# A change to a kernel

A Trainium2 kernel in Tile for eight cores. Each change is traced through the code before it is run; then its result is given, and at the end why.

## The inputs

From the reference program:

~~~python
kernel_name = 'mk_rec_standalone_d1_rec_r8_3d0e9f'
_drawn_inputs = setup_float32
def setup_float32(seed: int=0):
    np.random.seed(seed)
    _w = jnp.asarray
    def _rec_inputs():
        import jax
        import jax.numpy as jnp
        _rk = jax.random.key(0)
        r_inputs = -0.000520686 + 1.00062 * jax.random.normal(jax.random.fold_in(_rk, 1), (512, 256), jnp.float32)
        return r_inputs
    r_inputs = _rec_inputs()
    def _L0_rec_setup():
        import jax, jax.numpy as jnp
        import numpy as np
        NUM_FIELDS = 32
        EMBED_DIM = 64
        CIN_UNITS = [128, 128, 128]
        BATCH = 1024
        key = jax.random.key(0)
        ks = jax.random.split(key, 9)
        inputs = jax.random.normal(ks[0], (BATCH, NUM_FIELDS * EMBED_DIM), dtype=jnp.float32)
        W1 = jax.random.normal(ks[1], (CIN_UNITS[0], NUM_FIELDS * NUM_FIELDS), dtype=jnp.float32) * 0.02
        b1 = jax.random.normal(ks[2], (CIN_UNITS[0],), dtype=jnp.float32) * 0.02
        W2 = jax.random.normal(ks[3], (CIN_UNITS[1], NUM_FIELDS * CIN_UNITS[0]), dtype=jnp.float32) * 0.02
        b2 = jax.random.normal(ks[4], (CIN_UNITS[1],), dtype=jnp.float32) * 0.02
        W3 = jax.random.normal(ks[5], (CIN_UNITS[2], NUM_FIELDS * CIN_UNITS[1]), dtype=jnp.float32) * 0.02
        b3 = jax.random.normal(ks[6], (CIN_UNITS[2],), dtype=jnp.float32) * 0.02
        fc_W = jax.random.normal(ks[7], (1, sum(CIN_UNITS)), dtype=jnp.float32) * 0.02
        fc_b = jax.random.normal(ks[8], (1,), dtype=jnp.float32) * 0.02
        return {'inputs': inputs, 'W1': W1, 'b1': b1, 'W2': W2, 'b2': b2, 'W3': W3, 'b3': b3, 'fc_W': fc_W, 'fc_b': fc_b}
    _L0_rec_all = _L0_rec_setup()
    _L0_rec_in = {k: v for k, v in _L0_rec_all.items() if k in ('W1', 'b1', 'W2', 'b2', 'W3', 'b3', 'fc_W', 'fc_b')}
    del _L0_rec_all
    return {'r_inputs': r_inputs, 'L0_rec_W1': _L0_rec_in['W1'], 'L0_rec_b1': _L0_rec_in['b1'], 'L0_rec_W2': _L0_rec_in['W2'], 'L0_rec_b2': _L0_rec_in['b2'], 'L0_rec_W3': _L0_rec_in['W3'], 'L0_rec_b3': _L0_rec_in['b3'], 'L0_rec_fc_W': _L0_rec_in['fc_W'], 'L0_rec_fc_b': _L0_rec_in['fc_b']}
def setup_float32(seed=0):
    import zlib
    import numpy as np
    out = dict(_drawn_inputs(seed))
    spreads = {}
    factors = {}
    for name, (base, spread) in spreads.items():
        noise = np.random.default_rng([zlib.crc32(name.encode()), seed]).standard_normal(out[name].shape)
        drawn = base * np.exp(spread * noise) if base else spread * noise
        out[name] = jnp.asarray(drawn.astype(out[name].dtype))
    for name, factor in factors.items():
        out[name] = (out[name] * factor).astype(out[name].dtype)
    return out
def setup_inputs():
    return {k: jnp.asarray(v).astype(jnp.bfloat16) for k, v in setup_float32(0).items()}
~~~

## The kernel

This version passes the check below.

~~~python
import struct
from concourse import mybir
BF = mybir.dt.bfloat16
F32 = mybir.dt.float32
ALU = mybir.AluOpType
ACTF = mybir.ActivationFunctionType
ENG = mybir.EngineType
GROUPS = [list(range(8))]
ONE_PAIR = struct.unpack("f", struct.pack("I", 0x3F803F80))[0]
def input_shard_spec():
    m = ("core_a", "core_b", "hbm")
    return {
        "r_inputs": (m, None),
        "L0_rec_W1": (None, m),
        "L0_rec_W2": (None, m),
        "L0_rec_W3": (None, m),
    }
def kernel(tc, ins, outs):
    nc = tc.nc
    x, w1, w2, w3 = (ins[k] for k in ("r_inputs", "L0_rec_W1", "L0_rec_W2", "L0_rec_W3"))
    fcw, fcb = ins["L0_rec_fc_W"], ins["L0_rec_fc_b"]
    b1, b2, b3 = ins["L0_rec_b1"], ins["L0_rec_b2"], ins["L0_rec_b3"]
    with (
        tc.sbuf_pool(name="sb", bufs=1) as sb,
        tc.psum_pool(name="psA", bufs=4) as psA,
        tc.psum_pool(name="ps", bufs=1) as ps,
        nc.allow_non_contiguous_dma(reason="small vectors"),
        tc.manual_schedule(engines={ENG.PE, ENG.DVE, ENG.Activation, ENG.SP, ENG.Pool}),
    ):
        w3s = sb.tile([128, 4, 128], BF, name="w3s")
        w2s = sb.tile([128, 4, 128], BF, name="w2s")
        w1s = sb.tile([128, 128], BF, name="w1s")
        B = sb.tile([128, 512], BF, name="B")
        ones = sb.tile([128, 128], BF, name="ones")
        idn_t = sb.tile([128, 128], BF, name="idn_t")
        E = sb.tile([128, 6, 4, 32], BF, name="E")
        ad = [sb.tile([128, 512], BF, name=f"a{t}") for t in (6, 7)]
        fcc = sb.tile([128, 3], BF, name="fcc")
        b1b = sb.tile([128, 128], BF, name="b1b")
        b2c = sb.tile([128, 1], BF, name="b2c")
        b3c = sb.tile([128, 1], BF, name="b3c")
        X0e = sb.tile([128, 512], BF, name="X0e")
        LB = sb.tile([128, 129], BF, name="LB")
        dm = sb.tile([128, 512], BF, name="dm")
        x1 = sb.tile([128, 4, 129], F32, name="x1")
        sel = sb.tile([128, 2], F32, name="sel")
        v3m = sb.tile([128, 4], BF, name="v3m")
        v3t = sb.tile([128, 8, 4], BF, name="v3t")
        w1m = sb.tile([128, 128], BF, name="w1m")
        w1t = sb.tile([128, 8, 128], BF, name="w1t")
        cm = sb.tile([128, 256], BF, name="cm")
        C = sb.tile([128, 8, 128], BF, name="C")
        fcbb = sb.tile([2, 1], BF, name="fcbb")
        fcbf = sb.tile([2, 1], F32, name="fcbf")
        ym = sb.tile([2, 4], BF, name="ym")
        ya = sb.tile([2, 8, 4], BF, name="ya")
        ysum = sb.tile([128, 4], F32, name="ysum")
        junk = sb.tile([128, 4, 129], BF, name="junk")
        idn = idn_t[:]
        xv = x.rearrange("(b h4) (hh d) -> (h4 hh) b d", b=8, hh=4)
        nc.gpsimd.dma_start(out=fcc[:], in_=fcw.rearrange("a (j p) -> p (a j)", p=128))
        nc.sync.dma_start(out=X0e[0:32, :].rearrange("p (b d) -> p b d", b=8), in_=xv)
        nc.sync.dma_start(out=w3s[:].rearrange("p a b -> p (a b)"), in_=w3[:, :])
        nc.sync.dma_start(out=w1s[:], in_=w1[:, :])
        nc.sync.dma_start(out=w2s[:].rearrange("p a b -> p (a b)"), in_=w2[:, :])
        nc.vector.memset(ones[:].bitcast(F32), ONE_PAIR)
        nc.gpsimd.affine_select(out=idn, in_=ones[:], pattern=[[-1, 128]], compare_op=ALU.is_equal,
                                fill=0.0, base=0, channel_multiplier=1)
        nc.gpsimd.dma_start(out=b2c[:], in_=b2.rearrange("(p a) -> p a", a=1))
        nc.gpsimd.dma_start(out=b3c[:], in_=b3.rearrange("(p a) -> p a", a=1))
        nc.vector.memset(dm[:], 0.0)
        nc.scalar.activation(junk[0:1, 0, 0:1], dm[0:1, 0:1], ACTF.Copy)
        nc.vector.memset(LB[:], 0.0)
        nc.sync.dma_start(out=b1b[:], in_=b1.rearrange("(a p) -> a p", a=1).to_broadcast([128, 128]))
        for t, a in ((6, ad[0]), (7, ad[1])):
            nc.sync.dma_start(out=a[:], in_=X0e[4 * t:4 * t + 4, :].unsqueeze(1).to_broadcast([4, 32, 512]))
            if t == 6:
                nc.sync.dma_start(out=LB[32:33, 0:128], in_=fcw[0:1, 0:128])
                nc.sync.dma_start(out=fcbb[:], in_=fcb.rearrange("(p a) -> p a", a=1).to_broadcast([2, 1]))
        nc.vector.memset(x1[:, :, 128:129], 1.0)
        nc.vector.memset(sel[:], 0.0)
        nc.vector.memset(sel[0:64, 0:1], 1.0)
        nc.vector.memset(sel[64:128, 1:2], 1.0)
        nc.vector.memset(X0e[32:64, :].bitcast(F32), ONE_PAIR)
        nc.vector.memset(X0e[64:128, :].bitcast(F32), ONE_PAIR)
        nc.vector.tensor_copy(E[:, 0:4].rearrange("p t h g -> p (t h) g"),
                              idn[:, 0:16].unsqueeze(2).to_broadcast([128, 16, 32]))
        nc.scalar.activation(E[:, 4:6].rearrange("p t h g -> p (t h) g"),
                             idn[:, 16:24].unsqueeze(2).to_broadcast([128, 8, 32]), ACTF.Copy)
        x1ps = ps.tile([128, 4, 128], F32, name="x1ps")
        misc = ps.tile([128, 64], F32, name="misc")
        cps = ps.tile([128, 256], F32, name="cps")
        wps = ps.tile([128, 128], BF, name="w")
        def warm(n, cols=512):
            for _ in range(n):
                nc.tensor.matmul(x1ps[:].rearrange("p a b -> p (a b)")[:, 0:cols], dm[:, 0:128], dm[:, 0:cols],
                                 start=True, stop=True)
        with tc.collective(replica_groups=GROUPS, sems=5,
                           shared_outs=[v3t[:], w1t[:], C[:], LB[0:32, 0:128], ya[:]]) as cc:
            sv, sw, sc, sl, sy = cc.sems
            XX = [sb.tile([128, 512], BF, name=f"xx{t}") for t in range(8)]
            def rep(t):
                A = psA.tile([128, 512], F32, name="A")
                nc.tensor.matmul(A[:], E[:, t].rearrange("p a b -> p (a b)"), X0e[:], start=True, stop=True)
                return A
            def copy_a(t, A):
                a = sb.tile([128, 512], BF, name=f"a{t}")
                nc.scalar.activation(a[:], A[:], ACTF.Copy)
                return a
            def square(t, a, eng=None):
                (eng or nc.vector).tensor_mul(XX[t][:], a[:], B[:])
            warm(3)
            nc.tensor.matmul(x1ps[:].rearrange("p a b -> p (a b)"), dm[:, 0:128], dm[:], start=True, stop=False)
            A0 = rep(0)
            A1 = rep(1)
            nc.vector.tensor_copy(B[0:32, :], X0e[0:32, :])
            nc.scalar.activation(B[64:96, :], X0e[0:32, :], ACTF.Copy)
            nc.vector.tensor_copy(B[32:64, :], X0e[0:32, :])
            nc.vector.tensor_copy(B[96:128, :], X0e[0:32, :])
            for i in range(4):
                nc.tensor.matmul(misc[:, i:i + 1], w3s[:, i, :], fcc[:, 2:3], start=True, stop=True)
            nc.scalar.activation(v3m[:], misc[:, 0:4], ACTF.Copy)
            iv = cc.remote_dma_broadcast_einops(v3t[:], v3m[:], remote_sem=sv, repeat="R p f -> S p R f")
            cc.wait_inc(sv, iv, acquire=[v3t[:]])
            V3 = v3t[:].rearrange("p r f -> p (r f)")
            nc.tensor.transpose(wps[:], w1s[:], idn)
            nc.scalar.activation(w1m[:], wps[:], ACTF.Copy)
            iw = cc.remote_dma_broadcast_einops(w1t[:], w1m[:], remote_sem=sw, repeat="R p f -> S p R f")
            cc.wait_inc(sw, iw, acquire=[w1t[:]])
            square(0, A0)
            A2 = rep(2)
            A3 = rep(3)
            square(1, A1)
            a2 = copy_a(2, A2)
            a3 = copy_a(3, A3)
            square(2, a2)
            A4 = rep(4)
            for i in range(4):
                nc.tensor.matmul(cps[32 * i:32 * i + 32, 0:128], V3, w2s[:, i, :], start=True, stop=True,
                                 tile_position=(0, 32 * i))
            for i in range(4):
                nc.tensor.matmul(cps[32 * i:32 * i + 32, 128:256], fcc[:, 1:2].to_broadcast([128, 32]), w2s[:, i, :],
                                 start=True, stop=True, tile_position=(0, 32 * i))
            nc.tensor.matmul(misc[0:32, 8:9], V3, b2c[:], start=True, stop=True)
            nc.tensor.matmul(misc[32:33, 8:9], fcc[:, 1:2], b2c[:], start=True, stop=False)
            nc.tensor.matmul(misc[32:33, 8:9], fcc[:, 2:3], b3c[:], start=False, stop=True)
            nc.scalar.activation(cm[:], cps[:], ACTF.Copy)
            ic = cc.remote_dma_broadcast_einops(C[:], cm[:, 0:128], remote_sem=sc, repeat="R p f -> S p R f")
            cc.wait_inc(sc, ic, acquire=[C[:]])
            il = cc.remote_dma_broadcast_einops(LB[0:32, 0:128], cm[0:128:32, 128:256], remote_sem=sl,
                                                repeat="R h m -> S (R h) m")
            cc.wait_inc(sl, il, acquire=[LB[0:32, 0:128]])
            A5 = rep(5)
            nc.gpsimd.tensor_mul(XX[6][:], ad[0][:], B[:])
            square(4, A4)
            a5 = copy_a(5, A5)
            square(3, a3)
            square(5, a5)
            square(7, ad[1])
            nc.scalar.activation(LB[0:33, 128:129], misc[0:33, 8:9], ACTF.Copy)
            blk = [slice(128 * k, 128 * k + 128) for k in range(4)]
            for t in (0, 1, 2, 4, 3, 5, 7, 6):
                for k in range(4):
                    nc.tensor.matmul(x1ps[:, k], XX[t][:, blk[k]], w1t[:, t], start=False, stop=t == 6 and k == 3)
            nc.vector.tensor_add(x1[:, :, 0:128], x1ps[:], b1b[:].unsqueeze(1).to_broadcast([128, 4, 128]))
            dps = [psA.tile([128, 129], F32, name="A") for _ in range(4)]
            for k in range(4):
                nc.tensor.matmul(dps[k][:], X0e[:, blk[k]], LB[:, 0:129], start=True, stop=False)
                for t in range(8):
                    nc.tensor.matmul(dps[k][:, 0:128], XX[t][:, blk[k]], C[:, t], start=False, stop=t == 7)
                nc.vector.scalar_tensor_tensor(junk[:, k], dps[k][:], 1.0, x1[:, k], ALU.mult, ALU.mult,
                                               accum_out=ysum[:, k:k + 1])
            nc.vector.tensor_copy(fcbf[:], fcbb[:])
            nc.tensor.matmul(misc[0:2, 32:36], sel[:], ysum[:], start=True, stop=True)
            nc.vector.tensor_scalar(ym[:], misc[0:2, 32:36], fcbf[:], None, ALU.add)
            iy = cc.remote_dma_broadcast_einops(ya[:], ym[:], remote_sem=sy, repeat="R p f -> S p R f")
            cc.wait_inc(sy, iy, acquire=[ya[:]])
        nc.sync.dma_start(out=outs[0].rearrange("(r k i) a -> i (r k a)", r=8, k=4),
                          in_=ya[:].rearrange("p r k -> p (r k)"))
~~~

## The check

Each version is built for the chip and then run in the instruction-level simulator with its race detector on. The run must end, and the outputs must be finite and agree with the reference within bounds. A version can fail by a data race, a semaphore race, a deadlock, NaN or inf, wrong values, a read of memory that it has not written, or a refusal by the build. The simulator fills memory that was never written with NaN and refuses most reads of bytes that still belong to an earlier tile. Tile gives a tile its slot at its first write; tiles of one tag take their slots in the order in which the code first writes them, while other ready work may be reordered; a deadlock over slots is found when the kernel is built.

## Change 1, to the kernel above

~~~diff
--- before.py
+++ after.py
@@ -22,7 +22,7 @@
     b1, b2, b3 = ins["L0_rec_b1"], ins["L0_rec_b2"], ins["L0_rec_b3"]
     with (
         tc.sbuf_pool(name="sb", bufs=1) as sb,
-        tc.psum_pool(name="psA", bufs=4) as psA,
+        tc.psum_pool(name="psA", bufs=5) as psA,
         tc.psum_pool(name="ps", bufs=1) as ps,
         nc.allow_non_contiguous_dma(reason="small vectors"),
         tc.manual_schedule(engines={ENG.PE, ENG.DVE, ENG.Activation, ENG.SP, ENG.Pool}),
@@ -33,7 +33,12 @@
         B = sb.tile([128, 512], BF, name="B")
         ones = sb.tile([128, 128], BF, name="ones")
         idn_t = sb.tile([128, 128], BF, name="idn_t")
-        E = sb.tile([128, 6, 4, 32], BF, name="E")
+        E = sb.tile([128, 2, 4, 32], BF, name="E")
+        EW = sb.tile([128, 4, 32], BF, name="EW")
+        X0p = sb.tile([128, 512], BF, name="X0p")
+        yb = sb.tile([128, 4, 32], F32, name="yb")
+        yt0 = sb.tile([128, 65], F32, name="yt0")
+        yt1 = sb.tile([128, 2, 33], F32, name="yt1")
         ad = [sb.tile([128, 512], BF, name=f"a{t}") for t in (6, 7)]
         fcc = sb.tile([128, 3], BF, name="fcc")
         b1b = sb.tile([128, 128], BF, name="b1b")
@@ -43,18 +48,15 @@
         LB = sb.tile([128, 129], BF, name="LB")
         dm = sb.tile([128, 512], BF, name="dm")
         x1 = sb.tile([128, 4, 129], F32, name="x1")
-        sel = sb.tile([128, 2], F32, name="sel")
         v3m = sb.tile([128, 4], BF, name="v3m")
         v3t = sb.tile([128, 8, 4], BF, name="v3t")
         w1m = sb.tile([128, 128], BF, name="w1m")
         w1t = sb.tile([128, 8, 128], BF, name="w1t")
         cm = sb.tile([128, 256], BF, name="cm")
         C = sb.tile([128, 8, 128], BF, name="C")
-        fcbb = sb.tile([2, 1], BF, name="fcbb")
-        fcbf = sb.tile([2, 1], F32, name="fcbf")
-        ym = sb.tile([2, 4], BF, name="ym")
-        ya = sb.tile([2, 8, 4], BF, name="ya")
-        ysum = sb.tile([128, 4], F32, name="ysum")
+        fcbb = sb.tile([128, 1], BF, name="fcbb")
+        ym = sb.tile([128, 2], BF, name="ym")
+        ya = sb.tile([4, 8, 2], BF, name="ya")
         junk = sb.tile([128, 4, 129], BF, name="junk")
         idn = idn_t[:]
         xv = x.rearrange("(b h4) (hh d) -> (h4 hh) b d", b=8, hh=4)
@@ -73,24 +75,27 @@
         nc.vector.memset(LB[:], 0.0)
         nc.sync.dma_start(out=b1b[:], in_=b1.rearrange("(a p) -> a p", a=1).to_broadcast([128, 128]))
         for t, a in ((6, ad[0]), (7, ad[1])):
-            nc.sync.dma_start(out=a[:], in_=X0e[4 * t:4 * t + 4, :].unsqueeze(1).to_broadcast([4, 32, 512]))
+            nc.sync.dma_start(out=a[:], in_=B[4 * t:4 * t + 4, :].unsqueeze(1).to_broadcast([4, 32, 512]))
             if t == 6:
                 nc.sync.dma_start(out=LB[32:33, 0:128], in_=fcw[0:1, 0:128])
-                nc.sync.dma_start(out=fcbb[:], in_=fcb.rearrange("(p a) -> p a", a=1).to_broadcast([2, 1]))
+                nc.sync.dma_start(out=fcbb[:], in_=fcb.rearrange("(p a) -> p a", a=1).to_broadcast([128, 1]))
         nc.vector.memset(x1[:, :, 128:129], 1.0)
-        nc.vector.memset(sel[:], 0.0)
-        nc.vector.memset(sel[0:64, 0:1], 1.0)
-        nc.vector.memset(sel[64:128, 1:2], 1.0)
+        nc.vector.memset(yb[:], 0.0)
         nc.vector.memset(X0e[32:64, :].bitcast(F32), ONE_PAIR)
         nc.vector.memset(X0e[64:128, :].bitcast(F32), ONE_PAIR)
-        nc.vector.tensor_copy(E[:, 0:4].rearrange("p t h g -> p (t h) g"),
-                              idn[:, 0:16].unsqueeze(2).to_broadcast([128, 16, 32]))
-        nc.scalar.activation(E[:, 4:6].rearrange("p t h g -> p (t h) g"),
-                             idn[:, 16:24].unsqueeze(2).to_broadcast([128, 8, 32]), ACTF.Copy)
+        nc.vector.tensor_copy(E[:].rearrange("p t h g -> p (t h) g"),
+                              idn[:, 0:8].unsqueeze(2).to_broadcast([128, 8, 32]))
+        for t in range(2, 6):
+            r = 32 * (t % 4)
+            src = idn_t[r:r + 32, r + 4 * t:r + 4 * t + 4].unsqueeze(2).to_broadcast([32, 4, 32])
+            if t < 4:
+                nc.vector.tensor_copy(EW[r:r + 32], src)
+            else:
+                nc.scalar.activation(EW[r:r + 32], src, ACTF.Copy)
         x1ps = ps.tile([128, 4, 128], F32, name="x1ps")
         misc = ps.tile([128, 64], F32, name="misc")
-        cps = ps.tile([128, 256], F32, name="cps")
-        wps = ps.tile([128, 128], BF, name="w")
+        cw = ps.tile([128, 320], F32, name="cw")
+        cps, wps = cw[:, 0:256], cw[:, 256:320].bitcast(BF)
         def warm(n, cols=512):
             for _ in range(n):
                 nc.tensor.matmul(x1ps[:].rearrange("p a b -> p (a b)")[:, 0:cols], dm[:, 0:128], dm[:, 0:cols],
@@ -99,42 +104,52 @@
                            shared_outs=[v3t[:], w1t[:], C[:], LB[0:32, 0:128], ya[:]]) as cc:
             sv, sw, sc, sl, sy = cc.sems
             XX = [sb.tile([128, 512], BF, name=f"xx{t}") for t in range(8)]
+            x0n = X0e[:].rearrange("p (b u d) -> p u b d", b=8, u=2)
             def rep(t):
                 A = psA.tile([128, 512], F32, name="A")
-                nc.tensor.matmul(A[:], E[:, t].rearrange("p a b -> p (a b)"), X0e[:], start=True, stop=True)
+                nc.tensor.matmul(A[:], E[:, t].rearrange("p a b -> p (a b)"), x0n, start=True, stop=True)
                 return A
+            def rep32(t):
+                r = 32 * (t % 4)
+                A = psA.tile([128, 512], F32, name="A")
+                nc.tensor.matmul(A[:], EW[r:r + 32].rearrange("p a b -> p (a b)"), B[r:r + 32, :], start=True, stop=True)
+                return A
+            def permuted(out):
+                return out.rearrange("p (u b d) -> p u b d", b=8, u=2)
             def copy_a(t, A):
                 a = sb.tile([128, 512], BF, name=f"a{t}")
                 nc.scalar.activation(a[:], A[:], ACTF.Copy)
                 return a
             def square(t, a, eng=None):
                 (eng or nc.vector).tensor_mul(XX[t][:], a[:], B[:])
-            warm(3)
+            warm(2, 128)
+            warm(2)
             nc.tensor.matmul(x1ps[:].rearrange("p a b -> p (a b)"), dm[:, 0:128], dm[:], start=True, stop=False)
             A0 = rep(0)
             A1 = rep(1)
-            nc.vector.tensor_copy(B[0:32, :], X0e[0:32, :])
-            nc.scalar.activation(B[64:96, :], X0e[0:32, :], ACTF.Copy)
-            nc.vector.tensor_copy(B[32:64, :], X0e[0:32, :])
-            nc.vector.tensor_copy(B[96:128, :], X0e[0:32, :])
+            nc.vector.tensor_copy(permuted(B[0:32, :]), x0n[0:32])
+            nc.scalar.activation(permuted(B[64:96, :]), x0n[0:32], ACTF.Copy)
+            nc.vector.tensor_copy(permuted(B[32:64, :]), x0n[0:32])
+            nc.vector.tensor_copy(permuted(B[96:128, :]), x0n[0:32])
             for i in range(4):
                 nc.tensor.matmul(misc[:, i:i + 1], w3s[:, i, :], fcc[:, 2:3], start=True, stop=True)
             nc.scalar.activation(v3m[:], misc[:, 0:4], ACTF.Copy)
             iv = cc.remote_dma_broadcast_einops(v3t[:], v3m[:], remote_sem=sv, repeat="R p f -> S p R f")
             cc.wait_inc(sv, iv, acquire=[v3t[:]])
             V3 = v3t[:].rearrange("p r f -> p (r f)")
-            nc.tensor.transpose(wps[:], w1s[:], idn)
-            nc.scalar.activation(w1m[:], wps[:], ACTF.Copy)
+            nc.tensor.transpose(wps, w1s[:], idn)
+            nc.scalar.activation(w1m[:], wps, ACTF.Copy)
             iw = cc.remote_dma_broadcast_einops(w1t[:], w1m[:], remote_sem=sw, repeat="R p f -> S p R f")
             cc.wait_inc(sw, iw, acquire=[w1t[:]])
             square(0, A0)
-            A2 = rep(2)
-            A3 = rep(3)
+            A2, A3, A4, A5 = rep32(2), rep32(3), rep32(4), rep32(5)
             square(1, A1)
             a2 = copy_a(2, A2)
-            a3 = copy_a(3, A3)
+            square(3, A3)
             square(2, a2)
-            A4 = rep(4)
+            a4 = copy_a(4, A4)
+            nc.gpsimd.memset(X0p[:].bitcast(F32), ONE_PAIR)
+            nc.gpsimd.tensor_copy(X0p[0:32, :], B[0:32, :])
             for i in range(4):
                 nc.tensor.matmul(cps[32 * i:32 * i + 32, 0:128], V3, w2s[:, i, :], start=True, stop=True,
                                  tile_position=(0, 32 * i))
@@ -144,36 +159,46 @@
             nc.tensor.matmul(misc[0:32, 8:9], V3, b2c[:], start=True, stop=True)
             nc.tensor.matmul(misc[32:33, 8:9], fcc[:, 1:2], b2c[:], start=True, stop=False)
             nc.tensor.matmul(misc[32:33, 8:9], fcc[:, 2:3], b3c[:], start=False, stop=True)
-            nc.scalar.activation(cm[:], cps[:], ACTF.Copy)
+            nc.scalar.activation(cm[:], cps, ACTF.Copy)
             ic = cc.remote_dma_broadcast_einops(C[:], cm[:, 0:128], remote_sem=sc, repeat="R p f -> S p R f")
             cc.wait_inc(sc, ic, acquire=[C[:]])
             il = cc.remote_dma_broadcast_einops(LB[0:32, 0:128], cm[0:128:32, 128:256], remote_sem=sl,
                                                 repeat="R h m -> S (R h) m")
             cc.wait_inc(sl, il, acquire=[LB[0:32, 0:128]])
-            A5 = rep(5)
-            nc.gpsimd.tensor_mul(XX[6][:], ad[0][:], B[:])
-            square(4, A4)
             a5 = copy_a(5, A5)
-            square(3, a3)
+            square(6, ad[0])
+            square(4, a4)
             square(5, a5)
             square(7, ad[1])
             nc.scalar.activation(LB[0:33, 128:129], misc[0:33, 8:9], ACTF.Copy)
             blk = [slice(128 * k, 128 * k + 128) for k in range(4)]
-            for t in (0, 1, 2, 4, 3, 5, 7, 6):
+            for t in (0, 1, 3, 2, 6, 4, 5, 7):
                 for k in range(4):
-                    nc.tensor.matmul(x1ps[:, k], XX[t][:, blk[k]], w1t[:, t], start=False, stop=t == 6 and k == 3)
+                    nc.tensor.matmul(x1ps[:, k], XX[t][:, blk[k]], w1t[:, t], start=False, stop=t == 7 and k == 3)
             nc.vector.tensor_add(x1[:, :, 0:128], x1ps[:], b1b[:].unsqueeze(1).to_broadcast([128, 4, 128]))
             dps = [psA.tile([128, 129], F32, name="A") for _ in range(4)]
             for k in range(4):
-                nc.tensor.matmul(dps[k][:], X0e[:, blk[k]], LB[:, 0:129], start=True, stop=False)
+                nc.tensor.matmul(dps[k][:], X0p[:, blk[k]], LB[:, 0:129], start=True, stop=False)
                 for t in range(8):
                     nc.tensor.matmul(dps[k][:, 0:128], XX[t][:, blk[k]], C[:, t], start=False, stop=t == 7)
+                dh, bg = divmod(k, 2)
+                c = 2 * bg + dh
                 nc.vector.scalar_tensor_tensor(junk[:, k], dps[k][:], 1.0, x1[:, k], ALU.mult, ALU.mult,
-                                               accum_out=ysum[:, k:k + 1])
-            nc.vector.tensor_copy(fcbf[:], fcbb[:])
-            nc.tensor.matmul(misc[0:2, 32:36], sel[:], ysum[:], start=True, stop=True)
-            nc.vector.tensor_scalar(ym[:], misc[0:2, 32:36], fcbf[:], None, ALU.add)
-            iy = cc.remote_dma_broadcast_einops(ya[:], ym[:], remote_sem=sy, repeat="R p f -> S p R f")
+                                               accum_out=yb[:, c, 0:1])
+                if bg == 0:
+                    nc.vector.transpose(yt0[:, 32 * dh:32 * dh + 32], yb[:, c])
+                else:
+                    nc.vector.transpose(yt1[:, dh, 0:32], yb[:, c])
+                if k == 0:
+                    nc.vector.tensor_copy(yt0[:, 64:65], fcbb[:])
+                    nc.vector.tensor_copy(yt1[:, 0, 32:33], fcbb[:])
+                elif k == 1:
+                    nc.vector.reduce_sum(yt1[:, 1, 32:33], yt1[:, 0], axis=mybir.AxisListType.X)
+                elif k == 2:
+                    nc.vector.reduce_sum(ym[:, 0:1], yt0[:], axis=mybir.AxisListType.X)
+                else:
+                    nc.vector.reduce_sum(ym[:, 1:2], yt1[:, 1], axis=mybir.AxisListType.X)
+            iy = cc.remote_dma_broadcast_einops(ya[:], ym[0:128:32, :], remote_sem=sy, repeat="R p f -> S p R f")
             cc.wait_inc(sy, iy, acquire=[ya[:]])
-        nc.sync.dma_start(out=outs[0].rearrange("(r k i) a -> i (r k a)", r=8, k=4),
+        nc.sync.dma_start(out=outs[0].rearrange("(q g) a -> g (q a)", g=4),
                           in_=ya[:].rearrange("p r k -> p (r k)"))
~~~

### Trace

1. The diff, hunk by hunk.
   - `psA` goes from 4 to 5 buffers.
   - `E` shrinks to two selectors. `EW`, `X0p`, `yb`, `yt0` and `yt1` are new. `sel`, `fcbf` and `ysum` go. `fcbb` becomes [128, 1], `ym` [128, 2] and `ya` [4, 8, 2].
   - The two loads of `ad` now read `B[4t:4t+4]` instead of `X0e[4t:4t+4]`.
   - `EW` is filled per quadrant, two parts on DVE and two on ACT.
   - `cps` and `wps` become views of one PSUM tile, `cw`.
   - `rep` streams `x0n`, and `rep32` streams 32 rows of `B`. `B` is written in permuted column order.
   - A2 to A5 are made together. `XX[6]` moves to DVE, and Pool fills `X0p`.
   - The tail uses `yb`, 32x32 transposes and `reduce_sum`. The final DMA has a new layout.

2. PSUM space. `psA` takes 5 banks. `x1ps` is 4·128·4 = 2048 B, one bank; `misc` takes one; `cw` is 320·4 = 1280 B, padded to one. The total is 8 of 8 banks. The `wps` view is 64 fp32 words, or 128 bf16 columns, which fits the transpose. Its pairs are contiguous aligned words, so each element lands in its place.

3. Does sharing the `cw` bank harm anything? The transpose writes bytes 1024 to 1279, and ACT reads them into `w1m`. The later `cps` matmuls write bytes 0 to 1023 of the same bank. The Trainium skill's PSUM page says that `first_mm` clears bits and not data, and no group accumulates across these writes. PE against ACT on one bank is serialized by the bank tracker, because both views belong to one tensor. This closes.

4. Slots of tag "A". A0, A1, A2, A3 and A4 take slots 0 to 4. A5 is the sixth and needs slot 0, whose last reader is `square(0, A0)`. That DVE instruction is issued ahead and needs only A0 and `B`. The four `dps` tiles then take the slots of A1 to A4, released by `square(1, A1)`, `copy_a(2, A2)`, `square(3, A3)` and `copy_a(4, A4)`. None of these waits for `dps`, so there is no cycle.

5. The `EW` indices. For t=2, r=64 and the columns are 72 to 75; for t=3, r=96 and 108 to 111; for t=4, r=0 and 16 to 19; for t=5, r=32 and 52 to 55. Each picks local row 4t+h, so `rep32(t)` gives row 4t+h of `B[r:r+32]`. Operands of one matmul start on the same partition, one of 0, 32, 64 and 96, as the TensorE page allows. Each of the four outputs has its own bank, so row tiles do not meet in one bank.

6. The `ad` loads. The new line is `nc.sync.dma_start(out=a[:], in_=B[4 * t:4 * t + 4, :]...)`, with rows 24 to 27 for t=6 and 28 to 31 for t=7. Who writes those rows before it? Going down from the top, the lines before this loop write `fcc`, `X0e[0:32]`, `w3s`, `w1s`, `w2s`, `ones`, `idn`, `b2c`, `b3c`, `dm`, `junk`, `LB` and `b1b`. None writes `B`.

7. Where is the first write of `B`? It is `nc.vector.tensor_copy(permuted(B[0:32, :]), x0n[0:32])`, inside the collective block, after `A1 = rep(1)`. That stands after the DMA in code order. Could the dependency still run from this copy to the DMA? Dependencies follow the traced order, so the earlier read and the later write form a write-after-read pair: the copy has to wait for the DMA, not the reverse. SP and DVE are also under `manual_schedule`. The read therefore has no producer, where the old source, `X0e[0:32]`, was loaded by an earlier `nc.sync.dma_start`.

8. Does anything else give those bytes content? `B` is one untagged tile with its own name in a `bufs=1` pool and has no memset. At the DMA its 4x512 elements were never written, and the tile has not even received a slot, since that comes at first write. `square(6, ad[0])` and `square(7, ad[1])` would then need those bytes for `XX[6]`, `XX[7]` and every output. This suspicion does not close.

9. The permutation. Column u·256 + b·32 + d holds the old column b·64 + 32u + d. Block k has dh = k//2 and batch group bg = k%2, matching `divmod(k, 2)`. `X0p` copies `B[0:32]` after a whole memset, so `dps` and `XX` agree on column order. `X0p` is written on Pool before the first `dps` matmul reads it. Both Pool instructions cover partitions 0 to 31 on the same cores, and the pair is a tracked dependency.

10. The tail. k=0 and k=2 fill columns 0 to 63 of `yt0`, and column 64 is `fcbb`. k=1 fills `yt1[:, 0, 0:32]` and reduces it with the bias into `yt1[:, 1, 32]`; k=3 fills `yt1[:, 1, 0:32]` and reduces 33 values. Rows 0, 32, 64 and 96 hold batch 4bg+q, all written before reading. `yb` is zeroed, so the unused transpose inputs are finite. The output index is r·8 + bg·4 + q, which matches `(q g) a -> g (q a)` with g=4.

11. One doubt remains: `reduce_sum` writes bf16 `ym` directly. VectorE computes in fp32 inside, so the values stay close. Whether the builder objects to a narrow reduce output is not settled by any printed line, and the Trainium skill does not say.

12. Weighing. The certain fault on every schedule is the DMA of `B[24:28]` and `B[28:32]` ahead of any write of `B`. The bf16 reduce output is only a possible refusal. NaN in `XX[6]` would not be the first thing met. The forecast is a failure by a read of memory that was never written.

Verdict before the run: it reads memory that it has not written, or goes out of bounds (chance of passing: 4 in 100).

### Result

The version was refused by the build.

~~~text
ValueError: Not accumulating in float32! This might be a precision bug. Fix or silence `with nc.allow_low_precision(reason=...):`
~~~

## Trying a fix

The message refuses an accumulation whose output is not float32; it names no line. Step 11 left this as a doubt. Change 1 declares `ym` as BF and reduces straight into `ym[:, 0:1]` and `ym[:, 1:2]`; the third `reduce_sum` writes the F32 tile `yt1` and `accum_out` writes the F32 tile `yb`. The repair is to supply an F32 target for both sums and round once afterwards, so that `ya` stays bf16. The build stopped before any run, so steps 6 to 8 still stand: both `ad` loads read rows of `B` before its first write. Writing permuted `B[0:32]` ahead of those loads cures that, keeps the new column order, and leaves the loads outside the collective block.

~~~diff
--- before.py
+++ after.py
@@ -57,4 +57,5 @@
         fcbb = sb.tile([128, 1], BF, name="fcbb")
         ym = sb.tile([128, 2], BF, name="ym")
+        ymf = sb.tile([128, 2], F32, name="ymf")
         ya = sb.tile([4, 8, 2], BF, name="ya")
         junk = sb.tile([128, 4, 129], BF, name="junk")
@@ -75,4 +76,6 @@
         nc.vector.memset(LB[:], 0.0)
         nc.sync.dma_start(out=b1b[:], in_=b1.rearrange("(a p) -> a p", a=1).to_broadcast([128, 128]))
+        nc.vector.tensor_copy(B[0:32, :].rearrange("p (u b d) -> p u b d", b=8, u=2),
+                              X0e[0:32, :].rearrange("p (b u d) -> p u b d", b=8, u=2))
         for t, a in ((6, ad[0]), (7, ad[1])):
             nc.sync.dma_start(out=a[:], in_=B[4 * t:4 * t + 4, :].unsqueeze(1).to_broadcast([4, 32, 512]))
@@ -128,5 +131,4 @@
             A0 = rep(0)
             A1 = rep(1)
-            nc.vector.tensor_copy(permuted(B[0:32, :]), x0n[0:32])
             nc.scalar.activation(permuted(B[64:96, :]), x0n[0:32], ACTF.Copy)
             nc.vector.tensor_copy(permuted(B[32:64, :]), x0n[0:32])
@@ -196,7 +198,8 @@
                     nc.vector.reduce_sum(yt1[:, 1, 32:33], yt1[:, 0], axis=mybir.AxisListType.X)
                 elif k == 2:
-                    nc.vector.reduce_sum(ym[:, 0:1], yt0[:], axis=mybir.AxisListType.X)
+                    nc.vector.reduce_sum(ymf[:, 0:1], yt0[:], axis=mybir.AxisListType.X)
                 else:
-                    nc.vector.reduce_sum(ym[:, 1:2], yt1[:, 1], axis=mybir.AxisListType.X)
+                    nc.vector.reduce_sum(ymf[:, 1:2], yt1[:, 1], axis=mybir.AxisListType.X)
+            nc.vector.tensor_copy(ym[:], ymf[:])
             iy = cc.remote_dma_broadcast_einops(ya[:], ym[0:128:32, :], remote_sem=sy, repeat="R p f -> S p R f")
             cc.wait_inc(sy, iy, acquire=[ya[:]])
~~~

All three reductions now write F32, and one copy rounds both columns of `ymf` after they are filled. The early copy of `B` needs only the `X0e[0:32]` load, which SP issues before the `ad` loads, so no wait closes a cycle. `ymf` holds 8 B per partition. What remains is that the build has not yet judged the later lines: the 32-row matmuls starting at partition 96, the bitcast `wps` view and the four-dimensional moving operand. These look sound, which leaves a moderate risk. Chance of passing: 82 in 100.

The patched version passed the check.

The pass confirms that an F32 target for both sums, rounded once into `ym`, satisfies the build. The try was wrong to call the 32-row matmuls, the bitcast `wps` view and the four-dimensional moving operand later lines: they stand before the reductions in the code. They run too. Both faults are cured for the check. The run tested the hunks together, so it proves neither alone; the patched version was not run on a chip.

## Why change 1 failed

The deciding rule comes from the message: the output of a `reduce_sum` has to be float32, unless the kernel opens the named allowance. Before the change the tail had no `reduce_sum`: a matmul summed in F32 PSUM, `tensor_scalar` did the rounding, and `accum_out` wrote the F32 `ysum`.

For the early loads, the rule is that a dependency runs from an earlier write to a later read in traced order. Reading `X0e[0:32]` after its own load had protected them.

On a chip. The build refuses this version, so no program exists and nothing reaches a chip.

The trace in hindsight. Step 11 met the deciding line and left it as "not settled by any printed line". The section on the check lists a refusal by the build among the failures. With `ym` in BF as a reduction's output, and `nc.allow_non_contiguous_dma` the only allowance in the `with` list, such a refusal deserved more weight than "only a possible refusal" in step 12.

Step 12 then ranked the early read of `B` first, without asking which fault is met earlier. A refusal while the kernel is being built precedes any simulated read. Steps 6 to 8 hold as reading: the loads precede every write of `B`. The patched version puts a write ahead of them, though no run shows how that fault would have been reported.

To carry over. When a sum moves to an instruction such as `reduce_sum`, check the dtype of each output tile: sum into F32 and round in a separate copy, or open the allowance that the message names where a narrow sum is meant. Rank a build refusal above any fault that needs the program to run.
